# A change to a kernel

A Trainium2 kernel in raw Bass. Each change is traced through the code before it is run; then its result is given, and at the end why.

## The inputs

From the reference program:

~~~python
kernel_name = 'mk_cond_seq_d4_seqx_r4_98c09a'
~~~

The reference program's inputs, by name, type and shape:

~~~text
x: float32 [2, 1024, 256]
cond_1024: float32 [2, 256]
L0_cond_attention_weights: float32 [256, 16]
L0_cond_temperature: float32 [1, 1, 16]
L0_cond_values: float32 [256, 16, 64]
L0_cond_operator: float32 [1024, 256]
L0_cond_ff1: float32 [512, 256]
L0_cond_ff1_bias: float32 [1, 1, 256]
L0_cond_ff2: float32 [256, 256]
L0_cond_ff2_bias: float32 [1, 1, 256]
L0_cond_ln_gamma: float32 [256]
L0_cond_ln_beta: float32 [256]
L1_cond_norm1_w: float32 [256]
L1_cond_film1_w: float32 [256, 512]
L1_cond_film1_b: float32 [512]
L1_cond_q_w: float32 [256, 256]
L1_cond_q_b: float32 [256]
L1_cond_k_w: float32 [256, 256]
L1_cond_k_b: float32 [256]
L1_cond_v_w: float32 [256, 256]
L1_cond_v_b: float32 [256]
L1_cond_proj_w: float32 [256, 256]
L1_cond_proj_b: float32 [256]
L1_cond_norm2_w: float32 [256]
L1_cond_film2_w: float32 [256, 512]
L1_cond_film2_b: float32 [512]
L1_cond_mlp_w1: float32 [256, 1024]
L1_cond_mlp_b1: float32 [1024]
L1_cond_mlp_w2: float32 [1024, 256]
L1_cond_mlp_b2: float32 [256]
L2_cond_ln_g: float32 [256]
L2_cond_ln_b: float32 [256]
L2_cond_Wg: float32 [256, 256]
L2_cond_bg: float32 [256]
L2_cond_Wb: float32 [256, 256]
L2_cond_bb: float32 [256]
L2_cond_Wqkv: float32 [768, 256]
L2_cond_bqkv: float32 [768]
L2_cond_Wp: float32 [256, 256]
L2_cond_bp: float32 [256]
L2_cond_W1: float32 [1024, 256]
L2_cond_b1: float32 [1024]
L2_cond_W2: float32 [256, 1024]
L2_cond_b2: float32 [256]
L3_cond_W_ada: float32 [256, 256]
L3_cond_b_ada: float32 [256]
L3_cond_ln1_g: float32 [256]
L3_cond_ln1_b: float32 [256]
L3_cond_Wqkv: float32 [3072, 256]
L3_cond_qn_g: float32 [64]
L3_cond_qn_b: float32 [64]
L3_cond_kn_g: float32 [64]
L3_cond_kn_b: float32 [64]
L3_cond_Wout: float32 [256, 1024]
L3_cond_mlp_g: float32 [256]
L3_cond_mlp_b: float32 [256]
L3_cond_Wgate: float32 [8, 256]
L3_cond_fc1s: float32 [8, 1024, 256]
L3_cond_b1s: float32 [8, 1024]
L3_cond_fc2s: float32 [8, 256, 1024]
L3_cond_b2s: float32 [8, 256]
~~~

## The kernel

This version passes the check below. Parts that the changes do not touch are left out, as marked.

~~~python
from contextlib import ExitStack
import concourse.bass as bass
from concourse import mybir
F32 = mybir.dt.float32
BF16 = mybir.dt.bfloat16
F32R = mybir.dt.float32r
U32 = mybir.dt.uint32
ALU = mybir.AluOpType
ACT = mybir.ActivationFunctionType
AX = mybir.AxisListType
P = 128
B, S, D = 2, 1024, 256
# ... lines 13 to 17 left out
TC = C // P
# ... lines 19 to 85 left out
class Film:
# ... lines 87 to 111 left out
    def dve_gains(self, dve):
# ... lines 113 to 119 left out
        for i in range(2):
            for k in range(KF):
                dve.tensor_scalar(g["gain"][:, i, k, :], raw[:, i, k, :], 1.0, nw[i][:, k:k + 1],
                                  ALU.add, ALU.mult).then_inc(self.made, 1)
                dve.tensor_copy(g["shift"][:, i, k, :], raw[:, i, KF + k, :]).then_inc(self.made, 1)
# ... lines 125 to 266 left out
def layer0(nc, sems, g, w, w1, w2, w3):
    EPS_ATT, EPS_LN = 1e-30, 1e-6
    FT = H * 64 // P
    with Stage(nc, sems, "l0") as s:
# ... lines 271 to 304 left out
        (wload, awl, atts, attmax, attexp, attr, sel_m, selr, cum, rbs, cvs, rbc, ats, ops, opc, f1s, f1c, f2s,
         f2d, ch, lnd, pl, dens, los, stats, rstds, rload, whi, vlo, olo, chi, clo, ahi, alo, ohi, gained, shifted) = [s.sem(n) for n in (
             "weights", "aw", "att_scores", "att_max", "att_exp", "att_rows", "sel_made", "sel_rounded", "cumsum",
             "rb_sum", "cv_sum", "rb_copied", "at_made", "op_sum", "op_copied", "ff1_sum", "ff1_copied",
             "ff2_sum", "ff2_added", "dve_step", "normed", "pool_step", "weights_times_count", "weights_lo", "stats",
# ... lines 310 to 331 left out
        def _(pool):
# ... lines 333 to 355 left out
            def finish(c):
                for t in range(c * TC, (c + 1) * TC):
                    pool.wait_ge(lnd, t + 1)
                    pool.tensor_tensor(X[:, t, :], X[:, t, :], gam[:, :], ALU.mult).then_inc(gained, 1)
                    pool.wait_ge(gained, t + 1)
                    pool.tensor_tensor(X[:, t, :], X[:, t, :], bet[:, :], ALU.add).then_inc(shifted, 1)
# ... lines 362 to 364 left out
            for c in range(NC):
# ... lines 366 to 388 left out
                if c >= 1:
                    finish(c - 1)
            finish(NC - 1)
        @block.scalar
        def _(act):
# ... lines 394 to 423 left out
            for c in range(NC):
# ... lines 425 to 446 left out
                act.wait_ge(stats, c + 1)
# ... lines 448 to 535 left out
        def _(dve):
# ... lines 537 to 583 left out
            for c in range(NC):
# ... lines 585 to 623 left out
                dve.reciprocal(rstd[:, ts], rstd[:, ts]).then_inc(stats, 1)
# ... lines 625 to 628 left out
class NormTurn:
    def __init__(self, s, X, gain, shift, ident, banks, eps, mean=True, bufs=2, name="norm"):
        self.X, self.gain, self.shift, self.ident, self.banks = X, gain, shift, ident, banks
# ... lines 632 to 659 left out
    def act_root(self, act, c):
        act.wait_ge(self.inverse, c + 1)
        ts = slice(c * TC, (c + 1) * TC)
        act.activation(self.rstd[:, ts], self.rstd[:, ts], ACT.Sqrt).then_inc(self.root, 1)
    def dve_norm(self, dve, c):
        dve.wait_ge(self.root, c + 1)
        if c >= 2:
            dve.wait_ge(self.turned, (c - 1) * KF)
        for t in range(TC):
            tt = c * TC + t
            slot = self.xn[:, (c % 2) * TC + t, :]
            if self.mean:
                ins = dve.tensor_scalar(slot, self.X[:, tt, :], self.mv[:, tt, 0:1], self.rstd[:, tt:tt + 1],
                                        ALU.subtract, ALU.mult)
            else:
                ins = dve.tensor_scalar(slot, self.X[:, tt, :], self.rstd[:, tt:tt + 1], None, ALU.mult)
        ins.then_inc(self.normed, 1)
# ... lines 677 to 685 left out
    def act_scale(self, act, c):
        b = c * C // S
        for kf in range(KF):
            act.wait_ge(self.turned, c * KF + kf + 1)
            act.activation(self.out[:, c % self.bufs, kf, :], self.banks[kf][:, :], ACT.Identity,
                           bias=self.shift[:, kf, b:b + 1], scale=self.gain[:, kf, b:b + 1]).then_inc(self.ready, 1)
    def dve_start(self, dve):
        for c in range(2):
            self.dve_stats(dve, c)
            self.dve_norm(dve, c)
    def dve_next(self, dve, c):
        if c + 2 < NC:
            self.dve_norm(dve, c + 2)
        if c + 3 < NC:
            self.dve_stats(dve, c + 3)
    def act_start(self, act):
        self.act_root(act, 0)
        self.act_root(act, 1)
        self.act_scale(act, 0)
    def act_next(self, act, c):
        if c + 1 < NC:
            self.act_scale(act, c + 1)
        if c + 2 < NC:
            self.act_root(act, c + 2)
# ... lines 710 to 716 left out
def layer1_qkv(nc, sems, g, w, w2):
    with Stage(nc, sems, "l1qkv") as s:
# ... lines 719 to 724 left out
        nt = NormTurn(s, g["X"], g["gain"][:, 0], g["shift"][:, 0], g["ident"], bank[0:2], 1e-6, mean=False)
        kept, loaded, scaled, qks, qkc, vs, vc, qkh, qkl, vh, vl = (s.sem(n) for n in (
# ... lines 727 to 745 left out
        def _(act):
            nt.act_start(act)
            act.wait_ge(loaded, 96)
            act.activation(bqs[:, :], bq[:, :], ACT.Copy, scale=SC).then_inc(scaled, 1)
            act.wait_ge(scaled, 1)
# ... lines 751 to 764 left out
        def _(pe):
            nt.pe_turn(pe, 0)
            pe.wait_ge(loaded, 96)
            for c in range(NC):
# ... lines 769 to 779 left out
                for t in range(TC):
                    if c >= 1 and t % 2 == 0:
                        pe.wait_ge(vc, (c - 1) * TC + t + 2)
# ... lines 783 to 789 left out
        def _(dve):
# ... lines 791 to 793 left out
            def values(c):
# ... lines 795 to 797 left out
                for t in range(TC):
# ... lines 799 to 801 left out
                    dve.tensor_tensor(vf[:, t, :], bank[6 + t // 2][:, (t % 2) * D:(t % 2 + 1) * D],
                                      bv[:, :], ALU.add).then_inc(vc, 1)
                for t in range(TC):
                    dve.wait_ge(vc, c * TC + t + 1)
# ... lines 806 to 821 left out
def layer1_attention(nc, sems, g, w):
    with Stage(nc, sems, "l1att") as s:
# ... lines 824 to 848 left out
        def _(pe):
            use = [0]
            def turn(t):
                pe.wait_ge(exps, t + 1)
                for half in range(2):
                    if use[0] >= 2:
                        pe.wait_ge(emptied, use[0] - 1)
                    for i in range(TC):
                        mm = pe.transpose(ring[use[0] % 2][:, i * P:(i + 1) * P],
                                          prob[:, t % 2, (half * TC + i) * P:(half * TC + i + 1) * P], ident[:, :])
                    mm.then_inc(filled, 1)
                    use[0] += 1
# ... lines 861 to 884 left out
            for t in range(T + 1):
# ... lines 886 to 896 left out
                if t >= 1:
                    turn(t - 1)
# ... lines 899 to 902 left out
        def _(dve):
# ... lines 904 to 910 left out
            def residual(gr):
                if gr == 0:
                    dve.wait_ge(xbs, T)
                for half in range(2):
                    dve.wait_ge(filled, use[0] + 1)
                    for i in range(2):
                        t = gr * TC + half * 2 + i
                        ins = dve.scalar_tensor_tensor(X[:, t, :], ring[use[0] % 2][:, i * D:(i + 1) * D],
                                                       inv[:, t:t + 1], X[:, t, :], ALU.mult, ALU.add)
                    ins.then_inc(emptied, 1)
                    use[0] += 1
            for t in range(T + 1):
# ... lines 923 to 925 left out
                if t >= 1:
                    empty(t - 1)
                    if t % TC == 0:
# ... lines 929 to 932 left out
                        residual(gr)
# ... lines 934 to 959 left out
def layer1_mlp(nc, sems, g, w):
    F = 4 * D // P
    with Stage(nc, sems, "l1mlp") as s:
# ... lines 963 to 972 left out
        nt = NormTurn(s, X, g["gain"][:, 1], g["shift"][:, 1], g["ident"], bank[0:2], 1e-6, mean=False)
# ... lines 974 to 1003 left out
        def _(act):
# ... lines 1005 to 1009 left out
            nt.act_root(act, 0)
            high(range(2))
            nt.act_root(act, 1)
            nt.act_scale(act, 0)
            high(range(2, 4))
            for c in range(2, NC):
                nt.act_root(act, c)
# ... lines 1017 to 1065 left out
        def _(dve):
# ... lines 1067 to 1077 left out
            def residual(c):
                for t in range(c * TC, (c + 1) * TC):
                    dve.wait_ge(xbs, t + 1)
                    dve.wait_ge(downs, t // 2 + 1)
                    dve.tensor_tensor(X[:, t, :], bank[6 + t % TC // 2][:, (t % 2) * D:(t % 2 + 1) * D], xb[:, t, :],
                                      ALU.add).then_inc(downc, 1)
# ... lines 1084 to 1086 left out
            for c in range(NC):
                for j in range(F):
# ... lines 1089 to 1095 left out
                    if j == 4 and c + 2 < NC:
                        nt.dve_norm(dve, c + 2)
                if c >= 1:
                    residual(c - 1)
            residual(NC - 1)
class Heads:
# ... lines 1102 to 1104 left out
    def __init__(self, s, parts, V, out, ident, hd, vscale):
# ... lines 1106 to 1119 left out
        (self.scores, self.maxes, self.exps, self.invs, self.scaled, self.turned, self.emptied_d, self.emptied_a,
         self.outs, self.ocopied) = (s.sem(n) for n in (
             "scores", "maxes", "exps", "inverses", "scaled", "turned", "emptied_by_dve", "emptied_by_act",
# ... lines 1123 to 1163 left out
    def pe_program(self, pe):
# ... lines 1165 to 1176 left out
        def turn(g):
            pe.wait_ge(self.scaled, g + 1)
            self.need(pe, self.emptied_d, g)
            self.need(pe, self.emptied_a, g)
            for kk in range(TB):
                for half in range(2):
                    r = slice(half * P // 2, (half + 1) * P // 2)
                    mm = pe.transpose(self.ring[half][:, kk * P // 2:(kk + 1) * P // 2],
                                      self.prob[r, g % 4, kk * P:(kk + 1) * P], self.ident[r, r])
                    if kk == TB - 1:
                        mm.then_inc(self.turned, 1)
# ... lines 1188 to 1198 left out
        for g in range(TB * self.N + self.LAG + TB):
# ... lines 1200 to 1202 left out
            if 0 <= gt < TB * self.N:
                turn(gt)
# ... lines 1205 to 1219 left out
    def dve_program(self, dve):
        for g in range(TB * self.N + self.LAG):
# ... lines 1222 to 1227 left out
            if 1 <= g <= TB * self.N:
                q = (g - 1) % 4
                dve.wait_ge(self.exps, g)
                self.need(dve, self.scaled, g - 4)
# ... lines 1232 to 1252 left out
    def pool_program(self, pool):
        for g in range(TB * self.N):
            q = g % 4
            pool.wait_ge(self.invs, g + 1)
            pool.tensor_scalar(self.prob[:, q, :], self.prob[:, q, :], self.inv[:, q:q + 1], self.vscale,
                               ALU.mult, ALU.mult).then_inc(self.scaled, 1)
            if g >= self.ROUND and g % TB == 0 and (g - self.ROUND) // TB < self.side.PIECES:
                self.side.pool_split(pool, (g - self.ROUND) // TB)
class NarrowPairs:
# ... lines 1262 to 1267 left out
    def __init__(self, s, parts, V, out, ident, hd, vscale):
# ... lines 1269 to 1276 left out
        self.shift = s.sb("shift", [P, 4 * TB])
# ... lines 1278 to 1295 left out
    def sp_program(self, sp):
# ... lines 1297 to 1321 left out
        def place_shift(m):
            u = m % self.SLOTS
            sp.wait_ge(self.turned, m + 1)
            for h in range(2):
                for q in range(4):
                    r, row = 32 * q + h * 2 * TB, 64 * h + self.SPLIT
                    sp.dma_start(self.Q[row:row + 2, u, :].bitcast(F32).rearrange("a (t q w) -> a t q w", t=TB, q=4)[:, :, q, :],
                                 self.shift[r:r + 2 * TB, :]).then_inc(self.shifted, 16)
# ... lines 1330 to 1407 left out
    def dve_program(self, dve):
        for h in range(2):
            dve.memset(self.K[64 * h + 32:64 * h + 64, 0, :].bitcast(F32), 1.0).then_inc(self.ones, 1)
        for m in self.TURNS:
            for k in range(TB):
                mr, tr = self.ahead(m, k)
                if m == self.N - 2 and k == 4:
                    self.first.dve_inverse(dve, 0)
# ... lines 1416 to 1422 left out
                if tr == TB - 1:
# ... lines 1424 to 1432 left out
                    dve.transpose(self.shift[:, :], self.parts_nm[:, :].bitcast(F32)).then_inc(self.turned, 1)
# ... lines 1434 to 1472 left out
def layer2_qkv(nc, sems, g, w):
    HD = D // H
    with Stage(nc, sems, "l2qkv") as s:
# ... lines 1476 to 1481 left out
        nt = NormTurn(s, X, g["gain2"], g["shift2"], g["ident"], bank[0:2], 1e-5)
        sums, fulls, his, los, stored, vs, vc = (s.sem(n) for n in (
# ... lines 1484 to 1498 left out
        def _(act):
            nt.act_start(act)
            def qk(c):
                for n in range(4):
# ... lines 1503 to 1506 left out
                    act.activation(full[:, c % 2, n, :], bank[2 + n][:, :], ACT.Identity,
                                   bias=bc[:, m, i:i + 1]).then_inc(fulls, 1)
# ... lines 1509 to 1514 left out
        def _(pe):
            nt.pe_turn(pe, 0)
            for c in range(NC):
# ... lines 1518 to 1520 left out
                for n in range(4):
                    i, m = divmod(n, KF)
                    if c >= 1:
                        pe.wait_ge(fulls, (c - 1) * 4 + n + 1)
# ... lines 1525 to 1528 left out
                for t in range(TC):
                    if c >= 1 and t % 2 == 0:
                        pe.wait_ge(vc, (c - 1) * TC + t + 2)
# ... lines 1532 to 1538 left out
        def _(dve):
# ... lines 1540 to 1542 left out
            def split(c):
# ... lines 1544 to 1546 left out
                for n in range(4):
                    dve.wait_ge(fulls, c * 4 + n + 1)
# ... lines 1549 to 1552 left out
                for t in range(TC):
                    dve.wait_ge(vs, c * 2 + t // 2 + 1)
                    dve.tensor_tensor(V[:, b * H:(b + 1) * H, (c * TC + t) % TB, :],
                                      bank[6 + t // 2][:, (t % 2) * D:(t % 2 + 1) * D].rearrange("p (h d) -> p h d", h=H),
                                      bv, ALU.add).then_inc(vc, 1)
# ... lines 1558 to 1598 left out
def project_out(nc, sems, g, name, o):
    J, W = o.J, 32
    with Stage(nc, sems, name) as s:
# ... lines 1602 to 1606 left out
        tb = [s.ps(f"turned{kf}") for kf in range(KF)]
        lgb = s.ps("logits")
        zeroed, padded, his, los, sums, added, turned, xcopied, lgs, kept, back = (s.sem(n) for n in (
            "gate_zeros", "gate_weights", "out_hi", "out_lo", "sums", "added", "x_turned", "x_copied", "logits_made", "logits_kept", "logits_turned"))
# ... lines 1611 to 1624 left out
        def _(act):
            def copy(c):
                for kf in range(KF):
# ... lines 1628 to 1630 left out
                    act.activation(xT[:, c % 2, kf, :], tb[kf][:, :], ACT.Copy).then_inc(xcopied, 1)
# ... lines 1632 to 1641 left out
        def _(pe):
            def turn(c):
                pe.wait_ge(added, (c + 1) * TC)
                if c >= 1:
                    pe.wait_ge(xcopied, c * KF)
                for kf in range(KF):
                    for t in range(TC):
                        mm = pe.transpose(tb[kf][:, t * P:(t + 1) * P], X[:, c * TC + t, kf * P:(kf + 1) * P], ident[:, :])
                    mm.then_inc(turned, 1)
# ... lines 1651 to 1656 left out
            for c in range(NC):
                for t in range(TC):
                    n = c * 2 + t // 2
                    if n >= 4 and t % 2 == 0:
                        pe.wait_ge(added, (n - 3) * 2)
# ... lines 1662 to 1669 left out
                    if t == 1 and c >= 1:
                        turn(c - 1)
# ... lines 1672 to 1675 left out
            turn(NC - 1)
            logits(NC - 1)
            pe.wait_ge(kept, 1)
            for t in range(TC):
                mm = pe.transpose(tb[0][:, t * P:(t + 1) * P], byexpert[:, t * P:(t + 1) * P], ident[:, :])
            mm.then_inc(back, 1)
        @block.vector
        def _(dve):
# ... lines 1684 to 1692 left out
            for c in range(NC):
                for t in range(c * TC, (c + 1) * TC):
                    dve.wait_ge(sums, t // 2 + 1)
                    dve.tensor_tensor(X[:, t, :], bank[t // 2 % 4][:, (t % 2) * D:(t % 2 + 1) * D], X[:, t, :],
                                      ALU.add).then_inc(added, 1)
# ... lines 1698 to 1701 left out
            dve.wait_ge(back, 1)
            dve.tensor_copy(g["logits"][:, :, :].rearrange("p (c s) e -> p c s e", c=NC),
                            tb[0][:, :].rearrange("p (s c w) -> p c s w", s=TC, c=NC)[:, :, :, 0:E])
class ResultsL2:
    HD, J = D // H, KF
    SB = H * S // P
    def __init__(self, sems, g, out, w):
        (self.out, self.total), self.g, self.w = out, g, w
        V = g["V2"]
        early = V[:, 0:H, :, :].rearrange("p n t d -> p (n t d)")
        late = g["w2qkvT"]
        self.oT = [[early[:, i * C:(i + 1) * C] for i in range(4)],
                   [late[:, i * C:(i + 1) * C] for i in range(3)] + [g["l2_oT"][:, :]]]
        self.inv = V[:, H:2 * H, :, :].rearrange("p n t d -> p (n t d)").rearrange("p (c j w) -> p c j w", c=NC // B, j=self.J)
        self.bl, self.xbs = sems.sem("l2o_bias_loaded"), sems.sem("l2o_bias_added")
        self.sl, self.inverted, self.kept = ([sems.sem(f"l2o_{n}{b}") for b in range(B)] for n in ("sums", "inverted", "inverses_kept"))
        self.loaded, self.inv_loaded = ([sems.sem(f"l2o_{n}{c}") for c in range(NC)] for n in ("loaded", "inverses_loaded"))
        self.divided = sems.sem("l2o_divided")
    def flat(self, x, b):
        return x[b * H:(b + 1) * H, :].rearrange("n (a c) -> (n a) c", c=self.SB)
    def piece(self, c, j):
        b, i = c // (NC // B), c % (NC // B)
        return self.oT[b][i * self.J + j]
    def sp_bias(self, sp):
        sp.dma_start(self.g["br2p"][:, :], rows(self.w["bp"])).then_inc(self.bl, 16)
    def pool_bias(self, pool):
        X = self.g["X"]
        pool.wait_ge(self.bl, 16)
        for t in range(T):
            pool.tensor_tensor(X[:, t, :], X[:, t, :], self.g["br2p"][:, :], ALU.add).then_inc(self.xbs, 1)
    def sp_results(self, sp, b):
        sp.dma_start(self.g["l2_sums"][:, b, :], self.flat(self.total, b)).then_inc(self.sl[b], 16)
        for c in range(b * NC // B, (b + 1) * NC // B):
            n, at = P // self.HD, c * C % S
            for j in range(self.J):
                sp.dma_start(self.piece(c, j), self.out[b * H + j * n:b * H + (j + 1) * n, :, at:at + C]).then_inc(self.loaded[c], 16)
    def dve_inverse(self, dve, b):
        sm = self.g["l2_sums"][:, b, :]
        dve.wait_ge(self.sl[b], 16)
        dve.reciprocal(sm, sm).then_inc(self.inverted[b], 1)
    def sp_inverses(self, sp, b):
        sp.wait_ge(self.inverted[b], 1)
        sp.dma_start(self.flat(self.g["inverses"], b), self.g["l2_sums"][:, b, :]).then_inc(self.kept[b], 16)
        sp.wait_ge(self.kept[b], 16)
        for c in range(b * NC // B, (b + 1) * NC // B):
            if b == 1:
                sp.wait_ge(self.divided, NC // B * self.J)
            n, at = P // self.HD, c * C % S
            for j in range(self.J):
                src = self.g["inverses"][b * H + j * n:b * H + (j + 1) * n, at:at + C]
                sp.dma_start(self.inv[:, c % (NC // B), j, :],
                             src.unsqueeze(1).broadcast_to([n, self.HD, C])).then_inc(self.inv_loaded[c], 16)
    def dve_divide(self, dve, c):
        dve.wait_ge(self.loaded[c], 16 * self.J)
        dve.wait_ge(self.inv_loaded[c], 16 * self.J)
        for j in range(self.J):
            o = self.piece(c, j)
            dve.tensor_tensor(o, o, self.inv[:, c % (NC // B), j, :], ALU.mult).then_inc(self.divided, 1)
class NormTurnParts(NormTurn):
    def __init__(self, *args, **kw):
        super().__init__(*args, **kw)
        s, name = args[0], kw.get("name", "norm")
        self.parts = [s.sb(f"{name}_{n}", [P, self.bufs, KF, C], F32R) for n in ("hi", "lo")]
        self.written, self.split = s.sem(f"{name}_written"), s.sem(f"{name}_split")
    def act_scale(self, act, c):
        b = c * C // S
        if c >= self.bufs:
            act.wait_ge(self.split, (c - self.bufs + 1) * KF)
        for kf in range(KF):
            act.wait_ge(self.turned, c * KF + kf + 1)
            for to, sem in ((self.out[:, c % self.bufs, kf, :], self.written), (self.parts[0][:, c % self.bufs, kf, :], self.ready)):
                act.activation(to, self.banks[kf][:, :], ACT.Identity, bias=self.shift[:, kf, b:b + 1],
                               scale=self.gain[:, kf, b:b + 1]).then_inc(sem, 1)
    def dve_split(self, dve, c):
        for kf in range(KF):
            dve.wait_ge(self.written, c * KF + kf + 1)
            dve.wait_ge(self.ready, c * KF + kf + 1)
            dve.tensor_tensor(self.parts[1][:, c % self.bufs, kf, :], self.out[:, c % self.bufs, kf, :],
                              self.parts[0][:, c % self.bufs, kf, :].bitcast(F32), ALU.subtract).then_inc(self.split, 1)
    def wait_split(self, eng, c):
# ... lines 1782 to 1788 stand in the diff
        tb = s.ps("turns", (P, W))
        sumb = [s.ps(f"{n}_sum", (P, W)) for n in ("q", "k", "v")]
        nt = NormTurnParts(s, X, g["gain3"], g["shift3"], ident, [tb[:, kf * C:(kf + 1) * C] for kf in range(KF)], 1e-5)
        qk = s.sb("qk", [P, 2, 2 * W])
        sq = s.sb("sq", [P, 2 * W])
        xn = s.sb("xn", [P, 2 * W])
        ss, rstd = s.sb("ss", [P, 2, 2 * H]), s.sb("rstd", [P, 2, 2 * H])
        st2, mv2, rstd2 = s.sb("l2_st", [P, T, 6]), s.sb("l2_mv", [P, T, 2]), s.sb("l2_rstd", [P, T])
        heps = s.sb("head_eps", [P, 1])
        full = s.sb("full", [P, 2, W])
        vsb = s.sb("v", [P, 2, W])
        hi, lo = s.sb("hi", [P, 2, W], F32R), s.sb("lo", [P, 2, W], F32R)
        (sums, copied, squared, vs, vc, ch, inverse, root, normed, turned, fulls, his, los) = (s.sem(n) for n in (
            "qk_sum", "qk_copied", "squared", "v_sum", "v_copied", "chain", "inverse", "root", "normed", "turned",
            "full", "hi", "lo"))
        outs, added, ln2, inverse2, root2, scaled2, shifted2, done2, epsd = (s.sem(f"l2_{n}") for n in (
            "product", "added", "chain", "inverse", "root", "scaled", "shifted", "done", "head_eps"))
        stored, vstored = [s.sem(f"stored{i}") for i in range(2)], [s.sem(f"v_stored{i}") for i in range(2)]
        block = s.block()
        @block.sync
        def _(sp):
            o.sp_results(sp, 1)
            o.sp_inverses(sp, 1)
            for tt in range(T):
                b, at = tt // TB, tt % TB * P
                sp.wait_ge(vc, tt + 1)
                sp.dma_start(g["v3"][b, tt % TB, :, :], vsb[:, tt % 2, :]).then_inc(vstored[tt % 2], 16)
                for i in range(2):
                    for part, src, made in ((0, hi, his), (1, lo, los)):
                        sp.wait_ge(made, 2 * tt + i + 1)
                        sp.dma_start(g["q3k3"][i][part, b * H:(b + 1) * H, :, at:at + P].rearrange("(j a) d s -> (a d) j s", a=2),
                                     src[:, i, :].bitcast(F32).rearrange("p (j s) -> p j s", j=8)).then_inc(stored[i], 16)
            for i in range(2):
                sp.wait_ge(stored[i], T * 32)
                sp.wait_ge(vstored[i], T // 2 * 16)
        @block.tensor
        def _(pe):
            def turn(tt, i):
                n = 2 * tt + i
                pe.wait_ge(normed, tt + 1)
                if n >= 1:
                    pe.wait_ge(fulls, n)
                for j in range(8):
                    for h in range(2):
                        r = slice(h * P // 2, (h + 1) * P // 2)
                        mm = pe.transpose(tb[:, h * C + j * P // 2:h * C + (j + 1) * P // 2],
                                          xn[r, i * W + j * P:i * W + (j + 1) * P], ident[r, r])
                        if j == 7:
                            mm.then_inc(turned, 1)
            def out(c, bank):
                pe.wait_ge(o.divided, (c + 1) * J)
                for t in range(TC):
                    for jj in range(J):
                        mm = pe.matmul(bank[:, t * D:(t + 1) * D], o.piece(c, jj)[:, t * P:(t + 1) * P],
                                       wo[:, jj * D:(jj + 1) * D], start=jj == 0, stop=jj == J - 1)
                    if t % 2 == 1:
                        mm.then_inc(outs, 1)
# ... lines 1846 to 1858 stand in the diff
                        else:
                            pe.wait_ge(vc, tt)
                    for kf in range(KF):
                        for p_, (x, y) in enumerate(PASSES):
                            mm = pe.matmul(sumb[i][:, half * C:(half + 1) * C], nt.parts[x][:, c % 2, kf, t * P:(t + 1) * P],
                                           wp[y][:, (kf * 6 + j) * C:(kf * 6 + j + 1) * C],
                                           start=kf == 0 and p_ == 0, stop=kf == KF - 1 and p_ == 2)
                    if half:
                        mm.then_inc(sums if i < 2 else vs, 1)
# ... lines 1868 to 1882 stand in the diff
                turn(T - 1, i)
        @block.scalar
        def _(act):
            def root_l2(c):
                cs = slice(c * TC, (c + 1) * TC)
# ... lines 1888 to 1897 stand in the diff
                    act.wait_ge(stored[i], tt * 32)
                act.activation(hi[:, i, :], full[:, i, :], ACT.Copy).then_inc(his, 1)
            for tt in range(T):
                if tt in LATER:
                    if LATER[tt] >= 2:
                        act.wait_ge(vs, (LATER[tt] - 1) * TC)
                    nt.act_scale(act, LATER[tt])
                if tt >= 2:
                    act.wait_ge(normed, tt - 1)
                for i in range(2):
                    act.wait_ge(sums, tt * 2 + i + 1)
                    act.activation(qk[:, tt % 2, i * W:(i + 1) * W], sumb[i][:, :], ACT.Copy).then_inc(copied, 1)
                    if tt >= 1 and i == 0:
                        act.wait_ge(inverse, tt)
                    act.activation(sq[:, i * W:(i + 1) * W], sumb[i][:, :], ACT.Square).then_inc(squared, 1)
                if tt >= 1:
                    round_hi(tt - 1, 0)
                act.wait_ge(vs, tt + 1)
                if tt >= 2:
                    act.wait_ge(vstored[tt % 2], tt // 2 * 16)
                act.activation(vsb[:, tt % 2, :], sumb[2][:, :], ACT.Copy).then_inc(vc, 1)
                act.wait_ge(inverse, tt + 1)
                if tt == 0:
                    act.wait_ge(epsd, 1)
# ... lines 1922 to 1931 stand in the diff
        def _(dve):
            n = [0]
            def step(ins):
                n[0] += 1
                ins.then_inc(ch, 1)
                dve.wait_ge(ch, n[0])
            def scaled(tt, i):
                dve.wait_ge(turned, 2 * (2 * tt + i + 1))
                if tt >= 1:
                    dve.wait_ge(los, 2 * (tt - 1) + i + 1)
                dve.tensor_scalar(full[:, i, :].rearrange("p (j h q) -> p j h q", j=8, h=2),
                                  tb[:, :].rearrange("p (h j q) -> p j h q", h=2, j=8), g["headln"][:, 2 * i:2 * i + 1],
                                  g["headln"][:, 2 * i + 1:2 * i + 2], ALU.mult, ALU.add).then_inc(fulls, 1)
            def residual(c, bank):
                for t in range(TC):
                    tt = c * TC + t
                    dve.wait_ge(outs, tt // 2 + 1)
                    dve.tensor_tensor(X[:, tt, :], bank[:, t * D:(t + 1) * D], X[:, tt, :], ALU.add).then_inc(added, 1)
            steps = [0]
            def stats(c):
                cs = slice(c * TC, (c + 1) * TC)
                for t in range(c * TC, (c + 1) * TC):
                    dve.wait_ge(added, t + 1)
                    dve.bn_stats(st2[:, t, :], X[:, t, :]).then_inc(ln2, 1)
                for i, t in enumerate(range(c * TC, (c + 1) * TC)):
                    dve.wait_ge(ln2, steps[0] + i + 1)
                    dve.bn_aggr(mv2[:, t, :], st2[:, t, :]).then_inc(ln2, 1)
                dve.wait_ge(ln2, steps[0] + 2 * TC)
                dve.tensor_scalar(rstd2[:, cs], mv2[:, cs, 1], eps, None, ALU.add).then_inc(ln2, 1)
                steps[0] += 2 * TC + 1
                dve.wait_ge(ln2, steps[0])
                dve.reciprocal(rstd2[:, cs], rstd2[:, cs]).then_inc(inverse2, 1)
            def centre(c):
                if c >= 2:
                    dve.wait_ge(nt.turned, (c - 1) * KF)
                for t in range(TC):
                    tt = c * TC + t
                    dve.scalar_tensor_tensor(nt.xn[:, c % 2 * TC + t, :], X[:, tt, :], mv2[:, tt, 0:1],
                                             g["rgain2"][:, tt // TB, :], ALU.subtract, ALU.mult).then_inc(scaled2, 1)
            def finish(c):
                dve.wait_ge(root2, c + 1)
                for t in range(TC):
                    tt = c * TC + t
                    dve.wait_ge(scaled2, tt + 1)
                    dve.wait_ge(shifted2, tt + 1)
                    dve.scalar_tensor_tensor(X[:, tt, :], nt.xn[:, c % 2 * TC + t, :], rstd2[:, tt:tt + 1], X[:, tt, :],
                                             ALU.mult, ALU.add).then_inc(done2, 1)
            def normed_in(c):
                dve.wait_ge(done2, (c + 1) * TC)
                nt.dve_stats(dve, c)
            o.dve_inverse(dve, 1)
# ... lines 1983 to 1998 stand in the diff
                    nt.dve_split(dve, LATER[tt])
                dve.wait_ge(squared, (tt + 1) * 2)
                dve.tensor_reduce(ss[:, u, :], sq[:, :].rearrange("p (n d) -> p n d", d=HD), AX.X, ALU.add).then_inc(inverse, 1)
                if tt >= 1:
                    scaled(tt - 1, 1)
                dve.wait_ge(root, tt + 1)
                step(dve.reciprocal(rstd[:, u, :], rstd[:, u, :]))
# ... lines 2006 to 2027 stand in the diff
            pool.memset(heps[:, :], 1e-5).then_inc(epsd, 1)
            def shift(c):
                for t in range(c * TC, (c + 1) * TC):
                    pool.wait_ge(scaled2, t + 1)
                    pool.tensor_tensor(X[:, t, :], X[:, t, :], g["rshift2"][:, t // TB, :], ALU.add).then_inc(shifted2, 1)
# ... lines 2033 to 2040 stand in the diff
                    pool.wait_ge(his, 2 * tt + i + 1)
                    pool.tensor_tensor(lo[:, i, :], full[:, i, :], hi[:, i, :].bitcast(F32), ALU.subtract).then_inc(los, 1)
class ExpertWeights:
    F = 4 * D // P
    QW = 4
    def __init__(self, nc, sems, sb, w):
        self.w = w
        F = self.F
        self.n1, self.n2 = sb("moe_n1", [P, 2, KF * 4 * D]), sb("moe_n2", [P, 2, F * D])
        self.w1T = [sb(f"moe_w1T_{n}", [P, 2, KF * 4 * D], F32R) for n in ("hi", "lo")]
        self.w2T = [sb(f"moe_w2T_{n}", [P, 2, F * D], F32R) for n in ("hi", "lo")]
        self.loaded = [[sems.sem(f"moe_w{m + 1}_loaded{i}") for i in range(2)] for m in range(2)]
        self.high = [sems.sem(f"moe_w{m + 1}_hi") for m in range(2)]
        self.split = [sems.sem(f"moe_w{m + 1}_lo") for m in range(2)]
    def load(self, sp, e, m):
        if e >= 2:
            sp.wait_ge(self.split[m], (e - 1) * self.QW)
        dst, src = ((self.n1, "fc1T"), (self.n2, "fc2T"))[m]
        to = dst[:, e % 2, :].rearrange("p (k n) -> p k n", n=self.w[src].shape[2])
        sp.dma_start(to, self.w[src][e, :, :].rearrange("(k p) n -> p k n", p=P)).then_inc(self.loaded[m][e % 2], 16)
    def round_high(self, act, e, m, q):
        if q == 0:
            act.wait_ge(self.loaded[m][e % 2], 16 * (e // 2 + 1))
        act.activation(self.place(0, e, m, q), self.raw(e, m, q), ACT.Copy).then_inc(self.high[m], 1)
    def low(self, eng, e, m, q):
        eng.wait_ge(self.high[m], e * self.QW + q + 1)
        eng.tensor_tensor(self.place(1, e, m, q), self.raw(e, m, q), self.place(0, e, m, q).bitcast(F32),
                          ALU.subtract).then_inc(self.split[m], 1)
    def wait_split(self, eng, e, m):
        eng.wait_ge(self.split[m], (e + 1) * self.QW)
    def raw(self, e, m, q):
        return (self.n1, self.n2)[m][:, e % 2, q * C:(q + 1) * C]
    def place(self, part, e, m, q):
        return (self.w1T, self.w2T)[m][part][:, e % 2, q * C:(q + 1) * C]
def layer3_experts(nc, sems, g, w, out, ew):
    VALS = 6
    OHS = 2 * T
    STEPS = 15
    AHEAD = 3
    F, QW = ew.F, ew.QW
    PAIRS = F // 2
    with Stage(nc, sems, "choose") as s:
        X, ident = g["X"], g["ident"]
        bank = [s.ps(f"bank{i}") for i in range(6)]
        lb, cb = s.ps("logits"), s.ps("counts")
        y, spare = s.sb("y", [P, F, CAP]), s.sb("spare", [P, 2, KF * 2 * CAP])
        xn = s.sb("xn", [P, T, D])
        st, mv, rstd = s.sb("st", [P, T, 6]), s.sb("mv", [P, T, 2]), s.sb("rstd", [P, T])
        lg = s.sb("lg", [P, T, E])
        mx, tot = s.sb("mx", [P, T]), s.sb("tot", [P, T])
        gate = s.sb("gate", [P, E, T])
        same, below, tmp = s.sb("same", [P, P]), s.sb("below", [P, P]), s.sb("tmp", [P, P])
        G, gt, eq, rank, sel, pos = (s.sb(n, [P, P]) for n in ("G", "gt", "eq", "rank", "sel", "pos"))
        hit = spare[:, 0, 0:3 * P].rearrange("p (j q) -> p j q", j=3)
        zero = s.sb("zero", [P, P])
        cnt, off, need = s.sb("cnt", [P, 2]), s.sb("off", [P, 4]), s.sb("need", [P, 1])
        cnts, digit = s.sb("cnts", [P, 4]), s.sb("digit", [P, 4], U32)
        cur, cand, keep = s.sb("cur", [P, 1], U32), s.sb("cand", [P, 4], U32), s.sb("keep", [P, 4])
        posT = s.sb("posT", [P, E * T])
        slots = s.sb("slots", [P, P], BF16)
        above, posm = eq, gt
        valh = s.sb("val_halves", [P, E, T, CT, VALS], BF16)
        val = s.sb("val", [P, E, T, VALS], BF16)
        rest = s.sb("rest", [P, E, T])
        oh = s.sb("onehot", [P, OHS, P], BF16)
        nmean = s.sb("nmean", [P, T])
        part = s.sb("part", [P, 2, CT, VALS])
        (turned, copied, lgs, exped, summed, inverse, root, normed, made, ch, counts, cntd, gturned, posd, ohd, picked, vald,
         stored, ln, centred, split) = (s.sem(n) for n in (
             "turned", "copied", "logits_made", "exp", "gates_made", "inverse", "root", "normed", "masks_made", "chain",
             "counted", "counts_summed", "gates_turned", "pos_turned", "onehots", "picked", "values", "stored", "ln_chain", "centred",
             "gate_parts"))
        yodd = s.sem("y_hi_odd")
        indexed, halved = s.sem("indexed"), s.sem("values_by_half")
        idx, cgate = g["idx"], g["cgate"]
        b1, b2 = s.sb("b1", [P, E, F]), xn[:, T - E:T, :]
        tok = xn[:, 0:3 * CT, :].rearrange("p (u h) d -> p u h d", u=3)
        gT = spare[:, 0, :].rearrange("p (u k c) -> p u k c", u=2, k=KF)
        gp = [s.sb(f"gT_{n}", [P, 2, KF, CAP], F32R) for n in ("hi", "lo")]
        res = spare[:, 1, :].rearrange("p (u h d) -> p u h d", u=2, h=CT)
        yp = [s.sb(f"y_{n}", [P, 2, F, CAP], F32R) for n in ("hi", "lo")]
        tb, db = bank[0], bank[1]
# ... lines 2123 to 2218 left out
        def _(pe):
# ... lines 2220 to 2242 left out
            def tokens(e):
# ... lines 2244 to 2246 left out
                for kf in range(KF):
                    for h in range(CT):
                        mm = pe.transpose(tb[:, kf * CAP + h * P:kf * CAP + (h + 1) * P],
# ... lines 2250 to 2291 left out
        def _(act):
# ... lines 2293 to 2304 left out
            def tokens(e):
# ... lines 2306 to 2309 left out
                for kf in range(KF):
                    for to, sem in ((gT[:, e % 2, kf, :], gts), (gp[0][:, e % 2, kf, :], ghs)):
                        act.activation(to, tb[:, kf * CAP:(kf + 1) * CAP], ACT.Identity,
# ... lines 2313 to 2478 left out
def build(nc, d, out):
    w = [{short: d[f"L{i}_cond_{name}"] for short, name in SHORT[i].items()} for i in range(4)]
# ... lines 2481 to 2485 left out
    with ExitStack() as always:
# ... lines 2487 to 2493 left out
        sb(always, "shift", [P, 2, KF, B])
# ... lines 2495 to 2550 left out
def kernel(**inputs):
# ... lines 2552 to 2556 left out
    turned = {f"L{i}_cond_{name}" for i in range(4) for short, name in SHORT[i].items() if short.endswith("T")}
# ... lines 2558 to 2566 left out
~~~

## The check

Each version is built for the chip and then run in the instruction-level simulator with its race detector on. The run must end, and the outputs must be finite and agree with the reference within bounds. A version can fail by a data race, a semaphore race, a deadlock, NaN or inf, wrong values, a read of memory that it has not written, or a refusal by the build. The simulator fills memory that was never written with NaN and refuses most reads of bytes that still belong to an earlier tile.

## Change 1, to the kernel above

~~~diff
--- before.py
+++ after.py
@@ -1782,7 +1782,7 @@
         eng.wait_ge(self.split, (c + 1) * KF)
 def layer3_qkv(nc, sems, g, w, o):
     HD, W = 64, H * 64
-    OUT, LATER = {2: 2, 3: 3}, {1: 1, 7: 2, 9: 3}
+    OUT, LATER = {1: 2, 5: 3}, {2: 1, 6: 2, 10: 3}
     J, wo, eps = o.J, g["w2pT"], 1e-5
     with Stage(nc, sems, "l3qkv") as s:
         X, wp, ident = g["X"], (g["w3hi"], g["w3lo"]), g["ident"]
@@ -1846,13 +1846,15 @@
             out(0, sumb[0])
             out(1, sumb[1])
             nt.pe_turn(pe, 0)
-            pe.wait_ge(added, 2 * TC)
+            pe.wait_ge(added, TC)
             for tt in range(T):
                 c, t = divmod(tt, TC)
                 if t == 0:
                     nt.wait_split(pe, c)
                 for j in range(6):
                     i, half = divmod(j, 2)
+                    if tt == 0 and j == 2:
+                        pe.wait_ge(added, 2 * TC)
                     if tt >= 1 and half == 0:
                         if i < 2:
                             pe.wait_ge(squared, (tt - 1) * 2 + i + 1)
@@ -1868,15 +1870,15 @@
                     if j == 0 and tt in LATER:
                         pe.wait_ge(fulls, 2 * (tt - 1))
                         nt.pe_turn(pe, LATER[tt])
-                    if j == 0 and tt in OUT:
-                        pe.wait_ge(fulls, 2 * (tt - 1))
-                        out(OUT[tt], tb)
+                    if j == 1 and tt in OUT:
+                        pe.wait_ge(vc, tt)
+                        out(OUT[tt], sumb[2])
                     if tt >= 1 and j == 3:
                         if tt in LATER:
                             nt.wait_ready(pe, LATER[tt])
+                        turn(tt - 1, 0)
                         if tt in OUT:
                             pe.wait_ge(added, (OUT[tt] + 1) * TC)
-                        turn(tt - 1, 0)
                     if tt >= 1 and j == 4:
                         turn(tt - 1, 1)
             for i in range(2):
@@ -1888,10 +1890,9 @@
                 act.wait_ge(inverse2, c + 1)
                 act.activation(rstd2[:, cs], rstd2[:, cs], ACT.Sqrt).then_inc(root2, 1)
             root_l2(0)
-            root_l2(1)
             nt.act_root(act, 0)
             nt.act_scale(act, 0)
-            nt.act_root(act, 1)
+            root_l2(1)
             def round_hi(tt, i):
                 act.wait_ge(fulls, 2 * tt + i + 1)
                 if tt >= 1:
@@ -1922,10 +1923,12 @@
                 act.activation(rstd[:, tt % 2, :], ss[:, tt % 2, :], ACT.Sqrt, bias=heps[:, 0:1], scale=1.0 / HD).then_inc(root, 1)
                 if tt >= 1:
                     round_hi(tt - 1, 1)
-                if tt in (2, 3):
-                    root_l2(tt)
-                if tt in (5, 6):
-                    nt.act_root(act, tt - 3)
+                if tt == 0:
+                    nt.act_root(act, 1)
+                if tt in OUT:
+                    root_l2(OUT[tt])
+                if tt - 3 in OUT:
+                    nt.act_root(act, OUT[tt - 3])
             for i in range(2):
                 round_hi(T - 1, i)
         @block.vector
@@ -1983,16 +1986,15 @@
             residual(0, sumb[0])
             stats(0)
             centre(0)
+            finish(0)
+            normed_in(0)
+            nt.dve_norm(dve, 0)
             residual(1, sumb[1])
             stats(1)
-            finish(0)
-            normed_in(0)
+            nt.dve_split(dve, 0)
             centre(1)
-            nt.dve_norm(dve, 0)
             finish(1)
             normed_in(1)
-            nt.dve_split(dve, 0)
-            nt.dve_norm(dve, 1)
             for tt in range(T):
                 u = tt % 2
                 if tt in LATER:
@@ -2006,22 +2008,25 @@
                 dve.tensor_tensor(xn[:, :].rearrange("p (n d) -> p n d", d=HD),
                                   qk[:, u, :].rearrange("p (n d) -> p n d", d=HD),
                                   rstd[:, u, :].unsqueeze(2).broadcast_to([P, 2 * H, HD]), ALU.mult).then_inc(normed, 1)
-                if tt + 1 in OUT:
-                    residual(OUT[tt + 1], tb)
-                scaled(tt, 0)
                 if tt == 0:
                     o.dve_divide(dve, 2)
+                    nt.dve_norm(dve, 1)
+                if tt + 1 in OUT:
+                    residual(OUT[tt + 1], sumb[2])
+                scaled(tt, 0)
+                if tt == 3:
                     o.dve_divide(dve, 3)
-                if tt in (1, 2):
-                    stats(tt + 1)
-                if tt in (2, 3):
-                    centre(tt)
-                if tt in (3, 4):
-                    finish(tt - 1)
-                if tt in (4, 5):
-                    normed_in(tt - 2)
-                if tt in (5, 6):
-                    nt.dve_norm(dve, tt - 3)
+                for a, c in OUT.items():
+                    if tt == a - 1:
+                        stats(c)
+                    if tt == a:
+                        centre(c)
+                    if tt == a + 1:
+                        finish(c)
+                    if tt == a + 2:
+                        normed_in(c)
+                    if tt == a + 3:
+                        nt.dve_norm(dve, c)
             scaled(T - 1, 1)
         @block.gpsimd
         def _(pool):
@@ -2033,8 +2038,8 @@
             shift(0)
             shift(1)
             for tt in range(T):
-                if tt in (2, 3):
-                    shift(tt)
+                if tt - 1 in OUT:
+                    shift(OUT[tt - 1])
                 for i in range(2):
                     if tt >= 1:
                         pool.wait_ge(stored[i], tt * 32)
~~~

### Trace

1. Hunks in order, with no judgement yet.
- Constants: `OUT = {1: 2, 5: 3}`, `LATER = {2: 1, 6: 2, 10: 3}`.
- PE: the first wait falls from `added >= 8` to 4, and 8 is asked at tt 0, j 2.
- PE: `out` moves from `tb` at j 0 to `sumb[2]` at j 1, guarded by `vc`. `turn(tt - 1, 0)` now precedes the `added` wait.
- ACT: `root_l2(1)` moves behind `act_scale(0)`. `act_root(1)` moves to the end of tt 0. `root_l2(2/3)` move to tt 1/5 and `act_root(2/3)` to tt 4/8.
- DVE prologue: the order is now finish, stats and norm of chunk 0, then chunk 1. `dve_norm(1)` leaves it.
- DVE loop: divide(2), norm(1) and residual come before `scaled(tt, 0)`. Divide(3) is at tt 3. The chains follow `OUT`.
- Pool: `shift(2)` is at tt 2 and `shift(3)` at tt 6.

2. Sizes. `turn` slices `xn` up to 8*128 columns per i, so W is 1024 fp32. `tb` and the three `sumb` take two banks each, eight in all. C is 512, TC 4, T 16, TB 8, KF 2, J 2, NC 4. `out` writes 4*256 = 1024 columns, which fits `sumb[2]`. Each of its `start` groups ends before the next in that bank begins, so clearing the bank's written bits loses nothing.

3. Does the prologue complete? DVE: residual(0) needs outs 2, and added reaches 4. stats(0) raises inverse2 to 1 and centre(0) scaled2 to 4. finish(0) needs root2 1 (ACT `root_l2(0)` is first) and shifted2 4 (Pool `shift(0)`). normed_in(0) waits done2 4. dve_norm(0) needs nt.root 1, from ACT `act_root(0)`, which is second. PE has issued out(0) and out(1), then sits in pe_turn(0). ACT's act_scale(0) gets turned 1 and 2. DVE goes on to residual(1) and stats(1) (inverse2 2), then dve_split(0), which needs written and ready, both from act_scale(0). ACT then runs root_l2(1), which finish(1) needs. No cycle appears. The divides of chunks 0 and 1 lie outside the printed lines and are not touched.

4. Is `nt.xn` overwritten too soon by dve_norm(0)? finish(0) read slots 0-3, and normed_in(0) waits `done2 >= 4` before the norm writes them. For chunk 1 the wait is done2 8. Both are real semaphore waits on DVE.

5. Can PE overwrite an unread `sumb` at tt 0? j 0,1 use `sumb[0]`, read by residual(0) up to added 4, which is waited. j 2,3 use `sumb[1]`, whose reads end at added 8, waited at `j == 2` before the matmul. `sumb[2]` is fresh.

6. Trip tt 1 on PE. j 0 waits squared 1. j 1 finishes sums 3, then waits `vc >= 1`: ACT has copied V of tile 0 out of `sumb[2]`. out(2) waits divided 6, which DVE tt 0 supplies by divide(2). outs goes 5, 6. j 3 does turn(0,0), which needs normed 1. Then added 12 is waited before j 4 writes `sumb[2]`. residual(2) reads tiles 8, 9 after outs 5 (first bank) and 10, 11 after outs 6, so PE writes and DVE reads are never in one bank unordered.

7. Does DVE tt 0 stall? After normed 1 and divide(2), dve_norm(1) needs nt.root 2. ACT tt 0 ends with act_root(1), needing nt.inverse 2, set by normed_in(1) before the loop. residual(2) needs outs 6, reached without turn(0,0). scaled(0,0) needs turned 2, and turn(0,0) now comes before the PE wait on added. stats(2) follows.

8. `tb` at tt 1: turn(0,0) has no `fulls` wait. Its earlier content, pe_turn(0), was read by act_scale(0). The PE passed `wait_split(pe, 0)`, and dve_split waits `ready`, incremented by ACT's second read of each bank. This orders it although wait_ready no longer runs at tt 1.

9. Trip tt 2. PE waits fulls 2 (scaled(0,1), in DVE tt 1), then pe_turn(1), whose nt.normed 2 came in DVE tt 0. ACT tt 2 starts with act_scale(1), DVE tt 2 with dve_split(1). PE j 3 does wait_ready(1), then turn(1,0). Chunk 1 is needed at PE tt 4, so it is in time.

10. Could finish(2), now at DVE tt 2, lock with Pool? It needs shifted2 12 from `shift(2)` at Pool tt 2, after Pool tt 1's his 4. That comes from round_hi(1,1) at ACT tt 2, needing fulls 4: scaled(1,1), earlier in DVE tt 2. scaled(2,0), also before finish, needs turned 10 from PE tt 3 j 3 and los 3; PE tt 3 needs only ACT tt 2's squares and DVE's normed 3. root2 3 came at ACT tt 1, where inverse2 3 was set by stats(2) at DVE tt 0. No edge returns to finish(2).

11. The rest of chunk 2: normed_in(2) DVE tt 3, act_root(2) ACT tt 4, dve_norm(2) DVE tt 4. ACT reaches its root after round_hi(3,1), needing fulls 8 from scaled(3,1), issued before the norm. centre(2) at tt 1 overwrites slots 0-3 after nt.turned 2. dve_norm(2) follows done2 12.

12. Chunk 3: divide(3) at DVE tt 3 gives divided 8. PE tt 5 j 1 waits vc 5 and emits out(3), outs 8. residual(3) at DVE tt 4 gives added 16 before turn(4,1) is needed. stats tt 4, root_l2(3) ACT tt 5, centre tt 5 (nt.turned 4, from pe_turn(1)), shift Pool tt 6, finish tt 6, stats tt 7, act_root(3) ACT tt 8, norm tt 8. finish(3) needs his 12 from ACT tt 6, fulls 12 from scaled(5,1) earlier in DVE tt 6, like step 10.

13. Part buffers: act_scale(2) at tt 6 waits vs 4, so the matmuls of tiles 0-3 are done with slot 0. act_scale(3) at tt 10 waits vs 8 for slot 1. pe_turn(2) waits fulls 10 and pe_turn(3) fulls 18, so `tb` is drained. Splits land at DVE tt 6 and 10, before PE tt 8 and 12. The `inv` halves stay valid: SP loads chunks 2 and 3 into them behind divided 4 and does not refill them after that.

14. Weighing: call orders within every chain remain 0, 1, 2, 3, so cumulative counts keep their meaning. The bodies of pe_turn and dve_stats are left out but unchanged. The riskiest new access is out(2) and out(3) in `sumb[2]`, closed before by `pe.wait_ge(vc, tt)` and after by `pe.wait_ge(added, (OUT[tt] + 1) * TC)` ahead of j 4. The tightest liveness point is finish(2), closed in step 10. The forecast is a pass; the remaining risk is a missed cycle.

Verdict before the run: it passes the check (chance of passing: 90 in 100).

### Result

The version passed the check. It also gave the right result on a Trainium2 chip.

## Why change 1 passed

A near version deadlocked:

~~~text
DeadlockException: Deadlock detected!
simulate(): machine quiescent with 62 timeline(s) still parked — deadlock:
  core 0 I-10517: parked on SemWait { wait: SyncWait { sync_type: semaphore, id: 176, ant_name: Some("l3qkv_hi"), wait_mode: sem_ge_imm, wait_value: Some(1), wait_reg: None }, receive_overhead_ns: 0 }
  core 0 I-10761: parked on SemWait { wait: SyncWait { sync_type: semaphore, id: 129, ant_name: Some("l2o_divided"), wait_mode: sem_ge_imm, wait_value: Some(6), wait_reg: None }, receive_overhead_ns: 29 }
[cut]
~~~

From that version to this one:

~~~diff
--- before.py
+++ after.py
@@ -1983,4 +1983,5 @@
                 dve.wait_ge(done2, (c + 1) * TC)
                 nt.dve_stats(dve, c)
+            o.dve_inverse(dve, 1)
             residual(0, sumb[0])
             stats(0)
@@ -1988,5 +1989,4 @@
             finish(0)
             normed_in(0)
-            o.dve_inverse(dve, 1)
             nt.dve_norm(dve, 0)
             residual(1, sumb[1])
@@ -2009,10 +2009,10 @@
                                   qk[:, u, :].rearrange("p (n d) -> p n d", d=HD),
                                   rstd[:, u, :].unsqueeze(2).broadcast_to([P, 2 * H, HD]), ALU.mult).then_inc(normed, 1)
+                if tt == 0:
+                    o.dve_divide(dve, 2)
+                    nt.dve_norm(dve, 1)
                 if tt + 1 in OUT:
                     residual(OUT[tt + 1], sumb[2])
                 scaled(tt, 0)
-                if tt == 0:
-                    nt.dve_norm(dve, 1)
-                    o.dve_divide(dve, 2)
                 if tt == 3:
                     o.dve_divide(dve, 3)
~~~

The easiest place to break is DVE trip tt = 0. `residual(OUT[tt + 1], sumb[2])` waits `outs` 5 and then 6. PE raises these only in `out(2, sumb[2])`, behind `pe.wait_ge(o.divided, (c + 1) * J)`, which is 6 for c = 2. The prologue needs only `divided` 4, and DVE itself supplies 5 and 6 in `o.dve_divide(dve, 2)`. Here that call stands before the residual, so PE can proceed. For chunk 3 the divide is at tt 3 and the residual at tt 4.

In the near version `residual` and `scaled(tt, 0)` came before `o.dve_divide(dve, 2)`. DVE then waits for `outs` 5 while PE waits for `divided` 6, a closed cycle. The message shows `l2o_divided` parked at 6, which is PE's wait. `l3qkv_hi` parked at 1 is a first `his` wait, which both SP and Pool have; the message does not name the engine. No `his` comes, since ACT in trip 1 waits `sums` 4, which PE would raise at j 3, and stands before `round_hi(0, 0)`. That call would in turn need `fulls` 1 from `scaled(0, 0)`, queued behind the blocked residual. The diff also moves `o.dve_inverse(dve, 1)`, but PE at `divided` 6 has passed `added` 8, so DVE had already run that call in the near version. DVE's own parked wait is not in the printed part of the message.

The deciding rule comes from the code: each engine meets its waits in program order, so an engine must issue the increment another engine needs before waiting on that engine's answer.

The trace in hindsight. The forecast was right. Step 7 decided it: it lists divide(2) before residual(2) and ties `outs` 6 to PE, while step 6 gives "out(2) waits divided 6, which DVE tt 0 supplies by divide(2)". Step 12 places divide(3) at DVE tt 3, before the residual at tt 4. One phrase in step 10 is too narrow: PE tt 3 does not need only ACT tt 2's squares and DVE's normed 3, because `turn(2, 0)` also waits `fulls` 4. That count comes from `scaled(1, 1)`, earlier in DVE tt 2, so the conclusion of step 10 stands. Steps 9, 11 and 13 lean on the bodies of `pe_turn` and `dve_stats`, which are left out. The pass settles the doubt of a missed cycle for this version in the simulator, and the chip run gave the right result."}

To carry over. When a reordering makes one engine both supply a product's input and wait for that product, check that the supplying call comes first on that engine, with the semaphore counts written out for each chunk moved.
